# A change to a kernel

A Trainium2 kernel in raw Bass. Each change is traced through the code before it is run; then its result is given, and at the end why.

## The inputs

From the reference program:

~~~python
kernel_name = 'mk_perceiver_d2_seqx_r8_e969d4'
~~~

The reference program's inputs, by name, type and shape:

~~~text
x: float32 [16, 64, 256]
ctx_512: float32 [16, 128, 64]
L0_xattn_Wq: float32 [2048, 256]
L0_xattn_w_kc_q: float32 [16, 128, 192]
L0_xattn_w_kc_kv: float32 [16, 128, 64]
L0_xattn_W_qr: float32 [16, 192, 64]
L0_xattn_W_kr: float32 [16, 64, 64]
L0_xattn_Wo: float32 [256, 2048]
L0_attn_Wq: float32 [256, 256]
L0_attn_Wk: float32 [256, 256]
L0_attn_Wv: float32 [256, 256]
L0_attn_Wo: float32 [256, 256]
L0_ffn_SU_ug: float32 [256]
L0_ffn_SU_dp: float32 [1024]
L0_ffn_Wscale_ug: float32 [2048]
L0_ffn_Wscale_dp: float32 [256]
L0_ffn_W_up: float32 [1024, 256]
L0_ffn_W_gate: float32 [1024, 256]
L0_ffn_W_down: float32 [256, 1024]
L1_xattn_Wq: float32 [256, 256]
L1_xattn_Wkv_expand: float32 [512, 64]
L1_xattn_Wout: float32 [256, 256]
L1_attn_W_qkv: float32 [8192, 256]
L1_attn_W_z: float32 [4096, 256]
L1_attn_W_a: float32 [32, 256]
L1_attn_W_b: float32 [32, 256]
L1_attn_conv_w: float32 [8192, 4]
L1_attn_A_log: float32 [32]
L1_attn_dt_bias: float32 [32]
L1_attn_norm_w: float32 [128]
L1_attn_W_out: float32 [256, 4096]
L1_ffn_gate_w: float32 [32, 256]
L1_ffn_Wg: float32 [32, 96, 256]
L1_ffn_Wu: float32 [32, 96, 256]
L1_ffn_Wd: float32 [32, 256, 96]
~~~

## The kernel

This version passes the check below. Parts that the changes do not touch are left out, as marked.

~~~python
import numpy as np
import concourse.bass as bass
from concourse import mybir
from contextlib import ExitStack
F32 = mybir.dt.float32
ALU = mybir.AluOpType
ACT = mybir.ActivationFunctionType
AX = mybir.AxisListType
P = 128
B, S, D = 16, 64, 256
TILES = B * S // P
DC = D // P
L, DCTX = 128, 64
# ... lines 14 to 19 left out
HK, HV, DK = 16, 32, 128
# ... lines 21 to 23 left out
SUB = 16
PIECE = 4
BIG = 1e30
def shape_constants():
    cols, at = [], {}
    def put(name, a):
        a = np.asarray(a, np.float32)
        full = np.zeros((P, a.shape[1]), np.float32)
        full[:a.shape[0]] = a
        at[name] = (sum(c.shape[1] for c in cols), a.shape[1])
        cols.append(full)
    def rope(length, dim):
        inv = (np.float32(1.0) / np.float32(10000.0) ** (np.arange(0, dim, 2, dtype=np.float32) / np.float32(dim))).astype(np.float32)
        f = np.arange(length, dtype=np.float32)[:, None] * inv[None, :]
        return np.repeat(np.sin(f), 2, axis=-1), np.repeat(np.cos(f), 2, axis=-1)
    i, j = np.arange(P)[:, None], np.arange(P)[None, :]
    t, s = np.arange(P)[:, None] % S, np.arange(S)[None, :]
    put("ident", i == j)
    put("after", (i > j) & (i // S == j // S))
    had = np.array([[(-1.0) ** bin(a & b).count("1") for b in range(P)] for a in range(P)])
    put("had", had)
    put("nhad", -had)
    put("tril", t >= s)
    put("upper", t <= s)
# ... lines 48 to 54 stand in the diff
    sq, cq = rope(S, CQ)
    c0, c1, s0, s1 = cq[:, :HQ].T, cq[:, HQ:].T, sq[:, :HQ].T, sq[:, HQ:].T
    k = HQ - 64
    put("cosq", np.concatenate([np.concatenate([x, x[:k]]) for x in (c0, c1)] + [np.concatenate([c0[k:], c1[k:]])], axis=1))
    put("sinq", np.concatenate([np.concatenate([x, x[:k]]) for x in (s0, s1)] + [np.concatenate([-s0[k:], s1[k:]])], axis=1))
    sk, ck = rope(L, DCTX)
    sk = sk * np.where(np.arange(DCTX) < DCTX // 2, -1.0, 1.0)
    put("cosk", ck)
    put("sink", sk)
    put("coskT", np.concatenate([ck.T, ck.T]))
    put("sinkT", np.concatenate([sk.T, sk.T]))
    return np.concatenate(cols, axis=1), at
CONSTS, CONST_AT = shape_constants()
def build(nc, d, out):
    root = ExitStack()
    with root:
        def sb(ctx, name, shape):
            return ctx.enter_context(nc.sbuf_tensor(name, shape, F32))
        def semaphores(ctx, names, phase=""):
# ... lines 74 to 88 left out
        early = tuple(
            sb(root, name, shape) for name, shape in
            (("wkq", [P, DC * 2 * DK]), ("wv", [P, DC * 2 * DK]), ("wz", [P, DC * 2 * DK]), ("wc", [P, 2, 16]), ("wo", [P, 2, D]),
# ... lines 92 to 97 left out
        PS = root.enter_context(nc.psum_tensor("PS", [P, 8, 512], F32))
        def C(name, rows=P):
            o, n = CONST_AT[name]
            return con[0:rows, o:o + n]
# ... lines 102 to 121 left out
def phase1(nc, d, sb, semaphores, C, over, X, HT, PS, con, carrier, bn, mv, ve, rstd, hn, kvr, kvT, ctT, TTd, W2, weights, early, b1, q):
# ... lines 123 to 126 left out
    with ExitStack() as ctx:
# ... lines 128 to 143 left out
        tts = sb(ctx, "tts", [P, 2, 512])
        s = semaphores(ctx, "xa xb cons ctx ctt w0 w1 ug next zero kv kvd stats norm root turned hT cf wf cs ms ws "
# ... lines 146 to 151 left out
        with nc.Block() as block:
            @block.sync
            def _(sp):
# ... lines 155 to 159 left out
                def store(u, f):
                    sp.wait_ge(s[f"ts{f}"], u + 1)
                    for i in range(2):
                        h = 2 * u + i
                        sp.dma_start(TTd[:, f * 8:(f + 1) * 8, h:h + 1, :].rearrange("p b a s -> p b (a s)"),
                                     view(tts[64 * i:64 * i + DCTX, f, :])).then_inc(s["st0"] if f == 0 else q["st1"], 16)
# ... lines 166 to 202 left out
                sp.dma_start(X[:, 0:half, :], x[:, 0:half, :]).then_inc(s["xa"], 16)
# ... lines 204 to 228 left out
            def _(pe):
                def turn(t):
# ... lines 231 to 235 left out
                    mm.then_inc(s["turned"], 1)
# ... lines 237 to 445 left out
def phase2(nc, d, sb, semaphores, C, over, each, X, HT, PS, carrier, bn, mv, ve, rstd, hn, kvr, kvT, ctT, TTd, W2, weights, early, yA, acc, th, b1, q):
# ... lines 447 to 449 left out
    with ExitStack() as ctx:
# ... lines 451 to 479 left out
        def bank(p, k):
            return PS[:, 2 * p + k, :]
# ... lines 482 to 486 left out
        wk, wv, wz, wc, wo, nw, wab, al, dtb = early
        with nc.Block() as block:
# ... lines 489 to 500 left out
            def _(pe):
# ... lines 502 to 505 left out
                def score_x(t, b):
# ... lines 507 to 518 left out
                    for g in range(H0 // 4):
                        for r in range(2):
                            rows = slice(64 * r, 64 * r + DCTX)
# ... lines 522 to 577 left out
                def scores(t, a):
# ... lines 579 to 581 left out
                    for c in range(DC):
                        for b in range(2):
                            for r in range(2):
                                rows = slice(64 * r, 64 * r + 64)
# ... lines 586 to 604 left out
                def project_out(t, a):
                    p, n = at(t)
                    wo = aw[:, :, 3 * D:4 * D] if a == 0 else xw[:, :, D:2 * D]
# ... lines 608 to 685 left out
            def _(a):
# ... lines 687 to 744 left out
                def w_tanh(k):
                    a.wait_ge(s["w_conv"], 3 * k + 3)
                    a.activation(th[:, k % 2, :], acc[:, k % 2, :], ACT.Tanh, scale=0.5).then_inc(s["w_th"], 1)
                def keep_hadamard(t):
                    p, n = at(t)
                    a.wait_ge(s[f"fh{p}"], n + 1)
                    a.activation(qT[:, p, :, :], chunks(bank(p, 1)[:, 0:D]), ACT.Copy, scale=D ** -0.5).then_inc(s[f"fhs{p}"], 1)
                def tanh(t, b):
                    p, n = at(t)
                    a.wait_ge(s[f"ug{p}"], n * 2 + b + 1)
                    a.activation(b2[:, p, b * 512:(b + 1) * 512], bank(p, 1), ACT.Tanh, scale=0.5).then_inc(s[f"th{p}"], 1)
# ... lines 756 to 779 left out
            def _(g):
# ... lines 781 to 784 left out
                def lower(t, a):
                    p, n = at(t)
                    g.wait_ge(s[f"sm{p}"], n * 10 + a * 3 + 6)
                    g.tensor_tensor(probs(p), probs(p), each(mx[:, p, :], S), ALU.subtract).then_inc(s[f"sm{p}"], 1)
# ... lines 789 to 809 left out
            def _(v):
                def spread_x(t, b):
# ... lines 812 to 817 left out
                    v.tensor_tensor(probs_x(p, b), x, each(m, L), ALU.subtract).then_inc(s[f"sm{p}"], 1)
# ... lines 819 to 825 left out
                def residual(t, q):
                    p, n = at(t)
                    v.wait_ge(s[f"out{p}"], n * 4 + q + 1)
                    v.tensor_tensor(X[:, t, :], X[:, t, :], bank(p, q % 2)[:, 0:D], ALU.add).then_inc(s[f"res{p}"], 1)
# ... lines 830 to 840 left out
                def apply(t, q):
                    p, n = at(t)
                    if n * 4 + q:
                        v.wait_ge(s[f"turned{p}"], n * 4 + q)
                    v.wait_ge(s[f"root{p}"], n * 4 + q + 1)
                    v.tensor_scalar(hn[:, p, :], X[:, t, :], mv[:, p, 0:1], rstd[:, p, :],
                                    ALU.subtract, ALU.mult).then_inc(s[f"stats{p}"], 1)
# ... lines 848 to 880 left out
                def glu(t, b):
# ... lines 882 to 884 left out
                    v.scalar_tensor_tensor(y, b2[:, p, b * 512:(b + 1) * 512], 1.0, bank(p, 1), ALU.add, ALU.mult).then_inc(s[f"fy{p}"], 1)
                    v.wait_ge(s[f"fy{p}"], n * 4 + 2 * b + 1)
                    v.tensor_tensor(y, y, bank(p, 0), ALU.mult).then_inc(s[f"fy{p}"], 1)
# ... lines 888 to 915 left out
def phase3(nc, d, sb, semaphores, C, over, each, X, HT, PS, carrier, early, yA, acc, th, bn, mv, ve, rstd, hn, wg0):
    TK = B * S
    with ExitStack() as ctx:
        ga = sb(ctx, "ga", [P, TILES, 2 * HV])
        wk, wv, wz, wc, wo, nw, wab, al, dtb = early
# ... lines 921 to 928 left out
        t_blocks = nc.dram_tensor("t_blocks", (P, 2, SUB, SUB), F32, kind="Internal").ap()
# ... lines 930 to 936 left out
        dg = sb(ctx, "dg", [P, 2, TILES, S])
        so = sb(ctx, "so", [P, 2, TK])
        ogT = sb(ctx, "ogT", [P, 2, TK])
        z2 = sb(ctx, "z2", [P, TILES, 2, DK])
# ... lines 941 to 945 left out
        dd = sb(ctx, "dd", [P, 2, TILES])
        AT = sb(ctx, "AT", [P, 2, 2, TILES, S])
        PT = sb(ctx, "PT", [P, 2, 2, TILES, S])
        sy = sb(ctx, "sy", [P, SUB, SUB])
        ti = sb(ctx, "ti", [P, 2, SUB, SUB])
# ... lines 951 to 964 stand in the diff
        AHEAD = 3
        PLACE = (0, 3, 1, 4, 2, 5, 6, 7)
        ZB = (1, 1, 0, 1)
        LAST = HK - 1
# ... lines 969 to 977 left out
        def wide(b0):
            return PS[:, b0:b0 + 2, :].rearrange("p k n -> p (k n)")
        def bank(k):
            return PS[:, k, :].rearrange("p (n s) -> p n s", s=S)
        def pairs(c):
            return wide(2).rearrange("p (n c t) -> p n c t", c=2, t=S)[:, :, c, :]
# ... lines 984 to 991 left out
        def chain(k):
            return PS[:, k, :].rearrange("p (m a s) -> p m a s", a=2, s=SUB)
        def flat2(ap):
            return ap.rearrange("p m s -> p (m s)")
        def matrices(ap):
            return ap.rearrange("p h n s -> p (h n) s")
        def left(ap):
            return matrices(ap).rearrange("p m (a c s) -> p m a c s", a=2, c=2)[:, :, :, 0, :]
        def flat(ap):
            return ap.rearrange("p n c -> p (n c)")
        with nc.Block() as block:
            @block.sync
            def _(sp):
# ... lines 1005 to 1012 left out
                def load_out(h):
                    o = KW + VW + ZW
                    sp.dma_start(wo[:, :, :].rearrange("p c n -> p (c n)"), head(h)[:, o:o + 2 * D]).then_inc(s["oin"], 16)
                def load_taps(h):
                    sp.dma_start(wc[:, h % 2, :], head(h)[:, KW + VW + ZW + 2 * D:]).then_inc(s["cin"], 16)
                def blocks_out(h):
                    sp.wait_ge(s["av"], h * 2 + 2)
                    sp.dma_start(a_rows[:, :, :], AT[:, h % 2, :, :, :].rearrange("p h n t -> p (h n) t")).then_inc(s["d1"], 16)
                    sp.wait_ge(s["d1"], h * 16 + 16)
                    if h > 0:
                        sp.wait_ge(s["sub"], h * NS)
                    for q in range(S // SUB):
                        for b in range(2):
                            r = b * S + q * SUB
                            k = (q * 2 + b) * 2 * TILES
                            sp.dma_start(sy[k:k + 2 * TILES, :, :],
                                         a_rows[r:r + SUB, :, q * SUB:(q + 1) * SUB].rearrange("s m t -> m s t")).then_inc(s["sin"], 16)
                def blocks_in(h):
                    sp.wait_ge(s["sub"], h * NS + NS)
                    sp.dma_start(t_blocks[:, :, :, :], ti[:, :, :, :]).then_inc(s["d3"], 16)
                    sp.wait_ge(s["d3"], h * 16 + 16)
                    sp.wait_ge(s["zero"], h + 2)
                    for q in range(S // SUB):
                        for b in range(2):
                            r = b * S + q * SUB
                            k = (q * 2 + b) * 2 * TILES
                            sp.dma_start(matrices(T[r:r + SUB, :, :, :])[:, :, q * SUB:(q + 1) * SUB],
                                         t_blocks[k:k + 2 * TILES, 0, :, :].rearrange("m t s -> t m s")).then_inc(s["t16"], 16)
                    for q in range(S // SUB):
                        for b in range(2):
                            r = b * S + q * SUB
                            k = (q * 2 + b) * 2 * TILES
                            sp.dma_start(matrices(TT16[r:r + SUB, :, :, :])[:, :, q * SUB:(q + 1) * SUB],
                                         t_blocks[k:k + 2 * TILES, 1, :, :].rearrange("m t s -> t m s")).then_inc(s["u16"], 16)
                def step(j):
                    h = j + 1
                    if h + 1 < HK:
# ... lines 1050 to 1053 left out
                    if h < HK:
                        blocks_out(h)
                    if h + 1 < HK:
                        sp.wait_ge(s["pj"], h * NQ + 8)
                        load_v(h + 1)
                    if j > 0:
                        sp.wait_ge(s["wo"], j * 2)
# ... lines 1061 to 1077 left out
                sp.dma_start(wg0[:, :, :, :, :], d["moe_gu"][:, 0:PIECE, :, :, :]).then_inc(s["gin"], 16)
                for j in range(HK):
                    step(j)
                sp.wait_ge(s["gin"], 16)
            @block.tensor
            def _(pe):
                def project(h, q):
# ... lines 1085 to 1099 left out
                    elif h > 2:
                        pe.wait_ge(s["z2"], h * 4 + q - 5)
# ... lines 1102 to 1107 left out
                def project_z(j, m):
# ... lines 1109 to 1114 left out
                    elif j == 0:
                        pe.wait_ge(s["z2"], (1, 3)[m - 2])
                    elif j == LAST:
                        pe.wait_ge(s["z2"], j * 4 + max(0, m - 1))
                    elif m == 1 or m == 3:
                        pe.wait_ge(s["z2"], j * 4 + (m + 1) // 2)
# ... lines 1121 to 1128 left out
                def decay_sums(h):
                    for hv in range(2):
                        pe.wait_ge(s["gm"], h * 2 + hv + 1)
                        if hv == 0 and h == 1:
                            pe.wait_ge(s["e"], 2)
                            pe.wait_ge(s["z2"], 2)
                        elif hv == 0 and h == 2:
                            pe.wait_ge(s["gz"], 1)
                        elif hv == 0 and h > 2:
                            pe.wait_ge(s["xa"], h * 2 - 4)
                        pe.matmul(PS[:, 6 + hv, :], C("after"), flat(gm[:, hv, :, :]), start=True, stop=True).then_inc(s["dps"], 1)
                def scores(h):
                    pe.wait_ge(s["y"], h * NQ + (4 if h > 0 else 5))
                    if h > 0:
                        pe.wait_ge(s["dg"], h * 2)
                    if h > 1:
                        pe.wait_ge(s["ogs"], h * 2 - 2)
# ... lines 1146 to 1151 left out
                    if h == 1:
                        pe.wait_ge(s["vc"], 2)
# ... lines 1154 to 1159 left out
                def turn_v(h, hv):
                    pe.wait_ge(s["y"], h * NQ + 6 + 2 * hv)
                    if hv == 1:
                        pe.wait_ge(s["vc"], h * 2 + 1)
                    elif h < 2:
                        pe.wait_ge(s["av"], h * 2 + 2)
                        pe.wait_ge(s["pd"], h * 2 + 2)
                    else:
                        pe.wait_ge(s["xa"], h * 2 - 3)
# ... lines 1169 to 1227 stand in the diff
                    for n in range(TILES):
                        for b in range(2):
                            for hv in range(2):
                                w = slice(64 * b, 64 * b + S)
                                r = w if hv == 0 else slice(64 * (1 - b), 64 * (1 - b) + S)
# ... lines 1233 to 1236 left out
                def turn_out(g, hv):
                    pe.wait_ge(s[f"og{hv}"], g + 1)
                    if hv == 0:
                        if g < LAST:
                            pe.wait_ge(s["vc"], g * 2 + 4)
                        else:
                            pe.wait_ge(s["xa"], g * 2 - 1)
                    b0 = 2 if hv == 0 else 4
                    for n in range(TILES):
                        mm = pe.transpose(PS[:, b0 + n // 4, (n % 4) * P:(n % 4 + 1) * P], dl[:, hv, n, :], C("ident"))
                    mm.then_inc(s["ogt"], 1)
                def project_out(g, m):
                    if m == 0:
                        pe.wait_ge(s["ogs"], g * 2 + 2)
                        pe.wait_ge(s["wof"], g + 1)
                        if g + 2 < HK:
                            pe.wait_ge(s["av"], g * 2 + 6)
                            pe.wait_ge(s["pd"], g * 2 + 6)
                    if m == 2 and g < LAST:
                        pe.wait_ge(s["gz"], g * 2 + 3)
                    if m == 2 and g == LAST:
                        pe.wait_ge(s["xa"], g * 2)
                    for w in range(2):
                        n = 2 * m + w
                        for hv in range(2):
                            mm = pe.matmul(PS[:, wbank(m), w * D:(w + 1) * D], ogT[:, hv, n * P:(n + 1) * P], wo[:, hv, :],
                                           start=(hv == 0), stop=(hv == 1))
                    if m % 2:
                        mm.then_inc(s["wo"], 1)
                def step(j):
                    h, g = j + 1, j - 1
                    beside, tail = h < HK, g >= 0
                    if beside:
                        project(h, 0)
                    turn_v(j, 1)
                    if beside:
                        project(h, 1)
                        decay_sums(h)
                        project(h, 2)
                    if tail:
                        turn_out(g, 0)
                    if beside:
# ... lines 1279 to 1303 stand in the diff
                    if tail:
                        for m in range(4):
                            project_out(g, m)
                    if beside:
                        turn_v(h, 0)
# ... lines 1309 to 1325 left out
                def first():
                    project(1, 0)
                    turn_v(0, 1)
                    project(1, 1)
                    project_z(0, 2)
                    decay_sums(1)
                    project(1, 2)
# ... lines 1333 to 1350 stand in the diff
                    j, g = LAST, LAST - 1
                    turn_v(j, 1)
                    project_z(j, 0)
# ... lines 1354 to 1371 stand in the diff
                first()
                for j in range(1, LAST):
                    step(j)
                last()
                turn_out(LAST, 0)
# ... lines 1377 to 1380 left out
            def _(a):
                def tap(h, q):
# ... lines 1383 to 1387 left out
                    a.activation(acc[:, flows(h, q), :], PS[:, qbank(h, q), :], ACT.Copy, scale=wc[:, h % 2, 4 * c + 3:4 * c + 4]).then_inc(s["tap"], 1)
                def tanh(h, q):
                    a.wait_ge(s["conv"], nth(h, q) * 3 + 3)
                    a.activation(th[:, flows(h, q), :], acc[:, flows(h, q), :], ACT.Tanh, scale=0.5).then_inc(s["th"], 1)
                def tanh_z(j, m):
                    a.wait_ge(s["zz"], j * 4 + m + 1)
                    if j * 4 + m >= 2:
                        a.wait_ge(s["z2"], j * 4 + m - 1)
                    a.activation(thz[:, m % 2, :], PS[:, zbank(j, m), :], ACT.Tanh, scale=0.5).then_inc(s["zt"], 1)
                def decays(h):
                    for hv in range(2):
                        a.wait_ge(s["dps"], h * 2 + hv + 1)
# ... lines 1400 to 1416 stand in the diff
                        a.wait_ge(s["ms"], j * 4 - 3 + hv)
                    a.activation(so[:, hv, :], wide(obank(hv)), ACT.Square).then_inc(s["us"], 1)
                def keep_v(h, hv):
                    a.wait_ge(s["vt"], h * 2 + hv + 1)
                    if h > 0:
                        a.wait_ge(s["o"], h * 2 - 2 + hv + 1)
                    if hv == 0:
                        a.activation(flat(V[:, 0, :, :]), wide(2), ACT.Copy).then_inc(s["vc"], 1)
                    else:
                        a.activation(flat(V[64:P, 1, :, :]), wide(2)[0:64, :], ACT.Copy)
                        a.activation(flat(V[0:64, 1, :, :]), wide(2)[64:P, :], ACT.Copy).then_inc(s["vc"], 1)
                def swap_scale(h):
                    a.wait_ge(s["rr"], h * 7 + 5)
                    if h > 1:
                        a.wait_ge(s["mss"], h * 2 - 2)
                    a.activation(skx[64:P, h % 2, :], sk[0:64, h % 2, :], ACT.Copy)
                    a.activation(skx[0:64, h % 2, :], sk[64:P, h % 2, :], ACT.Copy).then_inc(s["sx"], 1)
                def scale_wo(g):
                    a.wait_ge(s["oin"], g * 16 + 16)
                    a.activation(wo[:, :, :], wo[:, :, :], ACT.Copy, scale=nw[:, :]).then_inc(s["wof"], 1)
                def keep_out(g, hv):
                    a.wait_ge(s["ogt"], g * 2 + hv + 1)
                    if g > 0:
                        a.wait_ge(s["wo"], g * 2)
                    a.activation(ogT[:, hv, :], wide(2 if hv == 0 else 4), ACT.Copy).then_inc(s["ogs"], 1)
                def step(j):
                    h, g = j + 1, j - 1
                    beside, tail = h < HK, g >= 0
                    if beside:
                        tap(h, 0)
                    keep_v(j, 1)
                    if beside:
# ... lines 1449 to 1452 left out
                        tanh(h, 1)
                    if tail:
                        keep_out(g, 0)
                    if beside:
                        tap(h, 3)
# ... lines 1458 to 1474 stand in the diff
                        tap(h, 6)
                        tanh(h, 6)
                        swap_scale(h)
                    tanh_z(j, 0)
                    if beside:
                        tap(h, 7)
                    tanh_z(j, 1)
                    if beside:
# ... lines 1483 to 1487 left out
                    if beside:
# ... lines 1489 to 1495 left out
                a.activation(ea, ea, ACT.Exp, scale=-1.0).then_inc(s["ab_a"], 1)
# ... lines 1497 to 1505 left out
                a.activation(nw[:, :], nw[:, :], ACT.Copy, scale=DK ** -0.5 / 4).then_inc(s["nws"], 1)
# ... lines 1507 to 1515 left out
                def first():
# ... lines 1517 to 1521 left out
                    decays(1)
                    tap(1, 2)
                    tanh(1, 1)
                    tanh_z(0, 3)
                    tap(1, 3)
# ... lines 1527 to 1539 stand in the diff
                    tap(1, 7)
                    tanh(1, 7)
                    for hv in range(2):
                        square_o(0, hv)
                    keep_v(1, 0)
                def last():
                    j, g = LAST, LAST - 1
                    keep_v(j, 1)
                    tanh_z(j, 0)
                    keep_out(g, 0)
# ... lines 1550 to 1560 stand in the diff
                first()
                for j in range(1, LAST):
                    step(j)
                last()
                scale_wo(LAST)
                keep_out(LAST, 0)
            @block.gpsimd
            def _(g):
                g.memset(T[:, :, :, :], 0.0).then_inc(s["zero"], 1)
                g.memset(TT16[:, :, :, :], 0.0).then_inc(s["zero"], 1)
# ... lines 1571 to 1579 left out
                def clear(j):
                    g.wait_ge(s["mt"], j * 2 + 2)
                    g.memset(T[:, :, :, :], 0.0).then_inc(s["zero"], 1)
                def factors(h):
                    par = h % 2
                    g.wait_ge(s["nm"], h + 1)
                    kh, qh = slice(0, TILES), slice(TILES, 2 * TILES)
# ... lines 1587 to 1599 left out
                    for hv in range(2):
                        g.wait_ge(s["ed"], h * 2 + hv + 1)
                        if h > 0:
                            g.wait_ge(s["pd"], h * 2)
# ... lines 1604 to 1607 left out
                def substitute(h):
                    if h > 0:
                        g.wait_ge(s["d3"], h * 16)
                    g.tensor_copy(ti[:, 0, :, :], C("eye16").rearrange("p (t s) -> p t s", s=SUB)).then_inc(s["sub"], 1)
                    g.wait_ge(s["sin"], h * 128 + 128)
                    for c in range(SUB - 1):
                        n, m = SUB - 1 - c, c + 1
                        t = tm[:, 0:n * m].rearrange("p (i k) -> p i k", k=m)
                        g.wait_ge(s["sub"], h * NS + 2 * c + 1)
                        g.tensor_tensor(t, each(sy[:, c, c + 1:SUB], m), over(ti[:, 0, c, 0:m], n), ALU.mult).then_inc(s["sub"], 1)
                        g.wait_ge(s["sub"], h * NS + 2 * c + 2)
                        g.tensor_tensor(ti[:, 0, c + 1:SUB, 0:m], ti[:, 0, c + 1:SUB, 0:m], t, ALU.subtract).then_inc(s["sub"], 1)
                    g.wait_ge(s["sub"], h * NS + NS - 1)
                    g.tensor_copy(ti[:, 1, :, :], ti[:, 0, :, :].rearrange("p t s -> p s t")).then_inc(s["sub"], 1)
                def gates(j):
                    g.wait_ge(s["ms"], j * 4 + 4)
                    g.tensor_tensor(ms[:, :, :].rearrange("p h n -> p (h n)"), ms[:, :, :].rearrange("p h n -> p (h n)"),
                                    C("mhalf")[:, 0:2 * TILES], ALU.pow).then_inc(s["fz"], 1)
                    g.wait_ge(s["fz"], j * 2 + 1)
                    g.tensor_tensor(ms[:, :, :], ms[:, :, :], over(rr[:, j % 2, TILES:2 * TILES], 2), ALU.mult).then_inc(s["fz"], 1)
                    g.wait_ge(s["fz"], j * 2 + 2)
                    for hv in range(2 if j < LAST else 1):
                        g.wait_ge(s["gz"], j * 2 + hv + 1)
                        g.tensor_tensor(dl[:, hv, :, :], dl[:, hv, :, :], each(ms[:, hv, :], DK), ALU.mult).then_inc(s[f"og{hv}"], 1)
# ... lines 1632 to 1653 left out
                for j in range(HK):
                    if j > 0:
                        gates(j - 1)
                    if j + 1 < HK:
                        factors(j + 1)
                    if j + 2 < HK:
# ... lines 1660 to 1664 left out
                    elif j + 1 < HK:
# ... lines 1666 to 1668 left out
                g.wait_ge(s["nst"], 9)
                g.tensor_tensor(rstd[:, :, 0], ve[:, :, 0], C("mhalf")[:, 0:4], ALU.pow).then_inc(s["nrt"], 1)
            @block.vector
            def _(v):
# ... lines 1673 to 1683 left out
                def silu(h, q):
                    c, f = q // 2, q % 2
                    v.wait_ge(s["th"], nth(h, q) + 1)
                    if h > 0:
                        if q == 0:
                            v.wait_ge(s["kk"], h)
                        if q == 4 or q == 6:
                            v.wait_ge(s["vt"], h * 2 - 1 + (q - 4) // 2)
# ... lines 1692 to 1694 left out
                def silu_z(j, m):
                    v.wait_ge(s["zt"], j * 4 + m + 1)
                    v.scalar_tensor_tensor(z2[:, 2 * m:2 * m + 2, :, :].rearrange("p n h c -> p (n h c)"), thz[:, m % 2, :], 1.0,
                                           PS[:, zbank(j, m), :], ALU.add, ALU.mult).then_inc(s["z2"], 1)
                def norms(h):
                    v.wait_ge(s["qq"], h + 1)
                    v.tensor_tensor(dg[:, 1, :, :], bank(4), over(C("eye"), TILES), ALU.mult).then_inc(s["dg"], 1)
                    v.wait_ge(s["kk"], h + 1)
                    v.tensor_tensor(dg[:, 0, :, :], pairs(0), over(C("eye"), TILES), ALU.mult).then_inc(s["dg"], 1)
                    if h > 0:
                        v.wait_ge(s["rr"], h * 7)
                    v.wait_ge(s["dg"], h * 2 + 2)
                    v.tensor_reduce(nm[:, :], matrices(dg[:, :, :, :]), AX.X, ALU.add).then_inc(s["nr"], 1)
                    v.wait_ge(s["nr"], h + 1)
                    v.tensor_scalar(nm[:, :], nm[:, :], 4e-12, None, ALU.max).then_inc(s["nm"], 1)
                def make_A(h, hv):
                    v.wait_ge(s["kk"], h + 1)
                    if h > 1:
                        v.wait_ge(s["mt"], h * 2 - 2)
                    v.wait_ge(s["ed"], h * 2 + hv + 1)
                    v.tensor_tensor(AT[:, h % 2, hv, :, :], pairs(0), Ed[:, hv, :, :], ALU.mult).then_inc(s["av"], 1)
# ... lines 1716 to 1728 stand in the diff
                    v.tensor_tensor(Ms[:, hv, :, :], bank(4 + hv), each(scale[:, j % 2, :], S), ALU.mult).then_inc(s["mss"], 1)
                def residual(g, m):
                    v.wait_ge(s["wo"], g * 2 + m + 1)
                    v.tensor_tensor(X[:, 4 * m:4 * m + 4, :], X[:, 4 * m:4 * m + 4, :],
                                    PS[:, wbank(2 * m):wbank(2 * m) + 2, :].rearrange("p k (w c) -> p (k w) c", w=2), ALU.add).then_inc(s["xa"], 1)
                def sum_o(hv):
                    v.tensor_reduce(ms[:, hv, :], so[:, hv, :].rearrange("p (n c) -> p n c", c=DK), AX.X, ALU.add).then_inc(s["ms"], 1)
                def gate(hv):
                    v.tensor_tensor(dl[:, hv, :, :], wide(obank(hv)).rearrange("p (n c) -> p n c", c=DK),
                                    z2[:, :, hv, :], ALU.mult).then_inc(s["gz"], 1)
                def level(j):
                    v.wait_ge(s["ms"], j * 4 + 2)
                    v.tensor_tensor(ms[:, :, :], ms[:, :, :], over(r2[:, j % 2, TILES:2 * TILES], 2), ALU.mult).then_inc(s["ms"], 1)
                    v.wait_ge(s["ms"], j * 4 + 3)
                    v.tensor_scalar(ms[:, :, :], ms[:, :, :], 1.0 / (4 * DK * DK), 1e-6, ALU.mult, ALU.add).then_inc(s["ms"], 1)
                def gates(j, tail):
                    v.wait_ge(s["us"], j * 2 + 1)
                    v.wait_ge(s["z2"], j * 4 + 4)
                    gate(0)
                    if j > 0:
                        v.wait_ge(s["fz"], j * 2)
                        v.wait_ge(s["og1"], j)
                    sum_o(0)
                    v.wait_ge(s["us"], j * 2 + 2)
# ... lines 1753 to 1757 left out
                def step(j):
                    h, g = j + 1, j - 1
                    beside, tail = h < HK, g >= 0
                    if beside:
                        conv(h, 0)
                        conv(h, 1)
                        silu(h, 0)
                        conv(h, 2)
                        silu(h, 1)
# ... lines 1767 to 1773 stand in the diff
                        silu(h, 4)
                        conv(h, 5)
                        silu(h, 5)
# ... lines 1777 to 1783 stand in the diff
                        conv(h, 7)
                        make_P(h, 0)
                        make_P(h, 1)
                    silu_z(j, 1)
                    for hv in range(2):
                        keep_M(j, hv)
                    if beside:
# ... lines 1791 to 1819 left out
                def first():
# ... lines 1821 to 1824 left out
                    conv(1, 2)
                    silu(1, 1)
                    silu_z(0, 3)
                    conv(1, 3)
                    silu(1, 2)
# ... lines 1830 to 1842 stand in the diff
                    make_P(1, 1)
                    for hv in range(2):
                        keep_M(0, hv)
                    conv(1, 7)
                    silu(1, 7)
                    gates(0, False)
                def last():
# ... lines 1850 to 1858 stand in the diff
                    residual(g, 0)
                    for hv in range(2):
                        v.wait_ge(s["us"], j * 2 + hv + 1)
                        if hv == 0:
                            v.wait_ge(s["fz"], j * 2)
# ... lines 1864 to 1867 left out
                    v.wait_ge(s["fz"], j * 2 + 2)
                    v.wait_ge(s["gz"], j * 2 + 2)
                    v.tensor_tensor(dl[:, 1, :, :], dl[:, 1, :, :], each(ms[:, 1, :], DK), ALU.mult).then_inc(s["og1"], 1)
                    residual(g, 1)
                def keep_second_out():
                    v.wait_ge(s["ogt"], LAST * 2 + 2)
                    v.wait_ge(s["wo"], LAST * 2)
                    v.tensor_copy(ogT[:, 1, :], wide(4)).then_inc(s["ogs"], 1)
                def stats(t):
                    v.bn_stats(bn[:, t, :], X[:, t, :]).then_inc(s["nst"], 1)
                    v.wait_ge(s["nst"], 2 * t + 1)
                    v.memset(carrier[:, :], 0.0)
                    v.bn_aggr(mv[:, t, :], bn[:, t, :]).then_inc(s["nst"], 1)
# ... lines 1881 to 1886 left out
                v.wait_ge(s["xa"], LAST * 2 + 1)
                for t in range(4):
                    stats(t)
                v.wait_ge(s["nst"], 8)
                v.tensor_scalar(ve[:, :, 0], mv[:, :, 1], 1e-5, None, ALU.add).then_inc(s["nst"], 1)
                residual(LAST, 1)
                v.wait_ge(s["nrt"], 1)
                for t in range(4):
                    v.tensor_scalar(hn[:, t, :], X[:, t, :], mv[:, t, 0:1], rstd[:, t, :], ALU.subtract, ALU.mult)
def phase4(nc, d, sb, semaphores, C, over, each, X, HT, PS, carrier, bn, mv, ve, rstd, hn, wg0, out):
# ... lines 1897 to 1902 left out
    with ExitStack() as ctx:
# ... lines 1904 to 1916 left out
        s = semaphores(ctx, "wsm wdn0 wdn1 " + "".join(f"wup{c} " for c in range(1, MC // PIECE))
                            + "stats root norm turned hT lgt rt le gu th y aw wt wb dn dt res stored", "p4_")
        def acc(t):
            return PS[:, HALF + t, :]
        def turned(f, t):
# ... lines 1922 to 1926 left out
        with nc.Block() as block:
            @block.sync
            def _(sp):
# ... lines 1930 to 1934 left out
                for c in range(1, MC // PIECE):
                    m = slice(c * PIECE, (c + 1) * PIECE)
                    sp.dma_start(wgu[:, (c - 1) * PIECE:c * PIECE, :, :, :], d["moe_gu"][:, m, :, :, :]).then_inc(s[f"wup{c}"], 16)
                    if c < 3:
                        m = slice((c - 1) * MC // 2, c * MC // 2)
# ... lines 1940 to 1945 left out
            def _(pe):
                def turn(f, t):
# ... lines 1948 to 1950 left out
                    for c in range(DC):
                        mm = pe.transpose(turned(f, t)[:, c * P:(c + 1) * P], hn[:, t, c * P:(c + 1) * P], C("ident"))
                    mm.then_inc(s["turned"], 1)
# ... lines 1954 to 2028 left out
            def _(a):
                def keep_hT(f, t, k):
                    n = f * HALF + t
                    a.wait_ge(s["turned"], k + 1 if f == 0 else HALF + k // 2 * 2 + 2)
                    a.activation(HT[:, :, n * P:(n + 1) * P], turned(f, t).rearrange("p (c n) -> p c n", c=DC), ACT.Copy).then_inc(s["hT"], 1)
# ... lines 2034 to 2036 left out
                def keep_weights(f):
                    a.wait_ge(s["wt"], f + 1)
                    a.activation(WB[:, f, :].rearrange("p (t n) -> p t n", t=HALF), weights(f), ACT.Copy, scale=0.5).then_inc(s["wb"], 1)
                def tanh(i):
# ... lines 2041 to 2043 left out
                    a.activation(th[:, i % 2, :], PS[:, 2 * (i % 2), :], ACT.Tanh, scale=0.5).then_inc(s["th"], 1)
# ... lines 2045 to 2147 left out
def layouts(i):
    def T(a):
# ... lines 2150 to 2152 left out
    ctx = g["ctx_512"]
# ... lines 2154 to 2177 left out
    wo = chunks(T(g["L1_attn_W_out"].T))
# ... lines 2179 to 2209 left out
~~~

## The check

Each version is built for the chip and then run in the instruction-level simulator with its race detector on. The run must end, and the outputs must be finite and agree with the reference within bounds. A version can fail by a data race, a semaphore race, a deadlock, NaN or inf, wrong values, a read of memory that it has not written, or a refusal by the build. The simulator fills memory that was never written with NaN and refuses most reads of bytes that still belong to an earlier tile. The race detector takes semaphore waits and drains, with what follows from them, as order. Queue order serves between TensorE's matmuls and transposes, except in the row-tile case below; on another engine it does not order a compute instruction's write after an earlier compute instruction's read, whatever the distance. It also counts as data races, when nothing orders them, two engines on one PSUM bank and 32-partition quadrant, reads included; two matmuls from different row tiles of one tiling mode into one bank and quadrant; and two Pool instructions in which different Q7 cores both read or both write the same 16 partitions, the cores being counted from each operand's start partition. A wait on an engine's compute instruction covers its earlier compute instructions. Most reads of SBUF or PSUM bytes last written under another tensor's name are refused, padding included.

## Change 1, to the kernel above

~~~diff
--- before.py
+++ after.py
@@ -48,7 +48,7 @@
     put("eye16", np.tile(np.eye(SUB).reshape(1, -1), (P, 1)))
     put("neg", np.where(t >= s, 0.0, -BIG))
     put("eye", t == s)
-    put("rows", np.concatenate([t // SUB == 1, t // SUB == 3, t // (2 * SUB) == 1], axis=1))
+    put("rows", np.concatenate([t // SUB == 1, t // SUB == 3, -1.0 * (t // (2 * SUB) == 1)], axis=1))
     put("head", np.arange(P)[:, None] % 64 // HD == np.arange(64 // HD)[None, :])
     put("mhalf", np.full((P, 32), -0.5))
     put("ones", np.ones((P, 1)))
@@ -951,14 +951,14 @@
         tm = sb(ctx, "tm", [P, SUB * SUB])
         T = sb(ctx, "T", [P, 2, TILES, S])
         TT16 = sb(ctx, "TT16", [P, 2, TILES, S])
-        TT = sb(ctx, "TT", [P, 2, TILES, S])
+        Zs = sb(ctx, "Zs", [P, 2, TILES, S // 2])
         Xs = sb(ctx, "Xs", [P, 2 * TILES, S // 2])
         Ms = sb(ctx, "Ms", [P, 2, TILES, S])
         V = sb(ctx, "V", [P, 2, TILES, DK])
         dl = sb(ctx, "dl", [P, 2, TILES, DK])
         ms = sb(ctx, "ms", [P, 2, TILES])
         s = semaphores(ctx, "ab_mm ab_v ab_a ab_p ab_b ab_g ab_r win vin zin cin oin nin nws pj tap conv th y zz zt z2 u16 qq kk dg nr nm rr gj gm dps e ed et av pd "
-                            "d1 sin sub d3 t16 tt tts x xs yy tu mt mss o us ms gz fz og0 og1 ogt ogs wo xa wof vt vc zero sx gin nst nrt nap", "p3_")
+                            "d1 sin sub d3 t16 x xs yy tu mt zs ct mss o us ms gz fz og0 og1 ogt ogs wo xa wof vt vc zero sx gin nst nrt nap", "p3_")
         NQ = 8
         NS = 2 * SUB
         QB = (0, 1, 0, 1, 0, 1, 0, 0)
@@ -1169,59 +1169,65 @@
                     for n in range(TILES):
                         mm = pe.transpose(PS[:, 2 + n // 4, (n % 4) * P:(n % 4 + 1) * P], y(2 + hv, 3 + hv, n * P, P)[:, 0, :], C("ident"))
                     mm.then_inc(s["vt"], 1)
-                def turn_T(j, hv):
-                    if hv == 0:
-                        pe.wait_ge(s["tu"], j * 2 + 1)
-                        if j == 0:
-                            pe.wait_ge(s["z2"], 4)
-                        if j + 1 < HK:
-                            pe.wait_ge(s["dg"], j * 2 + 3)
-                        else:
-                            pe.wait_ge(s["ogs"], j * 2)
-                    for n in range(TILES):
-                        for b in range(2):
-                            r = slice(64 * b, 64 * b + S)
-                            mm = pe.matmul(PS[r, 4 + hv, n * S:(n + 1) * S], T[r, hv, n, :], C("ident")[r, r], start=True, stop=True)
-                    mm.then_inc(s["tt"], 1)
-                def cross(j, k):
-                    if k == 4:
-                        pe.wait_ge(s["t16"], j * 128 + 128)
-                        if j + 1 < HK:
-                            pe.wait_ge(s["e"], j * 2 + 3)
-                        else:
-                            pe.wait_ge(s["xa"], j * 2 - 2)
+                def cross(j):
+                    pe.wait_ge(s["t16"], j * 128 + 128)
+                    if j + 1 < HK:
+                        pe.wait_ge(s["e"], j * 2 + 3)
+                    else:
+                        pe.wait_ge(s["xa"], j * 2 - 2)
                     for m in range(2 * TILES):
                         for b in range(2):
                             r = slice(64 * b, 64 * b + S)
-                            cols = left(T[r, :, :, :])[:, m, :, :] if k == 4 else matrices(T[r, :, :, :])[:, m, 0:2 * SUB]
-                            mm = pe.matmul(PS[r, 6, m * 2 * SUB:(m + 1) * 2 * SUB], matrices(AT[r, j % 2, :, :, :])[:, m, :], cols,
-                                           start=True, stop=True)
+                            mm = pe.matmul(PS[r, 6, m * 2 * SUB:(m + 1) * 2 * SUB], matrices(AT[r, j % 2, :, :, :])[:, m, :],
+                                           left(T[r, :, :, :])[:, m, :, :], start=True, stop=True)
                     mm.then_inc(s["x"], 1)
-                def grow(j, k):
-                    pe.wait_ge(s["xs"], j * 3 + (2 if k == 4 else 3))
-                    if k == 4:
-                        pe.wait_ge(s["u16"], j * 128 + 128)
-                        if j + 1 < HK:
-                            pe.wait_ge(s["e"], j * 2 + 4)
-                    else:
-                        pe.wait_ge(s["tts"], j * 2 + 2)
+                def grow(j):
+                    pe.wait_ge(s["xs"], j * 3 + 2)
+                    pe.wait_ge(s["u16"], j * 128 + 128)
+                    if j + 1 < HK:
+                        pe.wait_ge(s["e"], j * 2 + 4)
                     for m in range(2 * TILES):
                         for b in range(2):
                             r = slice(64 * b, 64 * b + S)
-                            turned = TT16 if k == 4 else TT
-                            mm = pe.matmul(PS[r, 7, m * 2 * SUB:(m + 1) * 2 * SUB], matrices(turned[r, :, :, :])[:, m, :], Xs[r, m, :],
+                            mm = pe.matmul(PS[r, 7, m * 2 * SUB:(m + 1) * 2 * SUB], matrices(TT16[r, :, :, :])[:, m, :], Xs[r, m, :],
                                            start=True, stop=True)
                     mm.then_inc(s["yy"], 1)
-                def mix(j, hv):
-                    if hv == 0:
-                        pe.wait_ge(s["tu"], j * 2 + 2)
-                    pe.wait_ge(s["pd"], j * 2 + hv + 1)
+                def place(hv, b):
+                    return 64 * b if hv == 0 else 64 * (1 - b)
+                def lower_cross(j):
+                    pe.wait_ge(s["tu"], j + 1)
                     for n in range(TILES):
                         for b in range(2):
-                            r = slice(64 * b, 64 * b + S)
-                            w = r if hv == 0 else slice(64 * (1 - b), 64 * (1 - b) + S)
-                            mm = pe.matmul(PS[w, 4 + hv, n * S:(n + 1) * S], T[r, hv, n, :], PT[r, j % 2, hv, n, :], start=True, stop=True)
-                    mm.then_inc(s["mt"], 1)
+                            for hv in range(2):
+                                r, w = slice(64 * b, 64 * b + S), place(hv, b)
+                                mm = pe.matmul(PS[w:w + S, 6 + hv, n * 2 * SUB:(n + 1) * 2 * SUB], AT[r, j % 2, hv, n, :], T[r, hv, n, 0:2 * SUB],
+                                               start=True, stop=True)
+                    mm.then_inc(s["x"], 1)
+                def mix(j):
+                    pe.wait_ge(s["pd"], j * 2 + 2)
+                    if j == 0:
+                        pe.wait_ge(s["z2"], 4)
+                    if j + 1 < HK:
+                        pe.wait_ge(s["dg"], j * 2 + 3)
+                    else:
+                        pe.wait_ge(s["ogs"], j * 2)
+                    for n in range(TILES):
+                        for b in range(2):
+                            for hv in range(2):
+                                r, w = slice(64 * b, 64 * b + S), place(hv, b)
+                                mm = pe.matmul(PS[w:w + S, 4 + hv, n * S:(n + 1) * S], T[r, hv, n, :], PT[r, j % 2, hv, n, :],
+                                               start=(n == 0), stop=(n == TILES - 1))
+                    mm.then_inc(s["mt"], 2)
+                def correct(j):
+                    pe.wait_ge(s["xs"], j * 3 + 3)
+                    pe.wait_ge(s["zs"], j + 1)
+                    for n in range(TILES):
+                        for b in range(2):
+                            for hv in range(2):
+                                w, m = place(hv, b), hv * TILES + n
+                                mm = pe.matmul(PS[w:w + 2 * SUB, 4 + hv, n * S + 2 * SUB:(n + 1) * S], Xs[w:w + S, m, :], Zs[w:w + S, hv, n, :],
+                                               start=False, stop=True, skip_group_check=True)
+                    mm.then_inc(s["ct"], 1)
                 def outs(j):
                     pe.wait_ge(s["mss"], j * 2 + 2)
                     pe.wait_ge(s["vc"], j * 2 + 2)
@@ -1279,25 +1285,22 @@
                         project(h, 3)
                     if tail:
                         turn_out(g, 1)
-                    cross(j, 4)
+                    cross(j)
                     if beside:
                         project(h, 4)
-                    grow(j, 4)
+                    grow(j)
                     if beside:
                         scores(h)
                         project(h, 5)
-                    turn_T(j, 0)
-                    turn_T(j, 1)
-                    cross(j, 5)
+                    lower_cross(j)
+                    mix(j)
                     if beside:
                         project(h, 6)
-                    grow(j, 5)
                     project_z(j, 0)
+                    correct(j)
                     if beside:
                         project(h, 7)
                     project_z(j, 1)
-                    for hv in range(2):
-                        mix(j, hv)
                     project_z(j, 2)
                     project_z(j, 3)
                     outs(j)
@@ -1333,18 +1336,15 @@
                     project_z(0, 3)
                     project(1, 3)
                     project(1, 4)
-                    cross(0, 4)
+                    cross(0)
                     scores(1)
-                    grow(0, 4)
+                    grow(0)
                     project(1, 5)
-                    turn_T(0, 0)
-                    turn_T(0, 1)
-                    cross(0, 5)
+                    lower_cross(0)
+                    mix(0)
                     project(1, 6)
-                    grow(0, 5)
+                    correct(0)
                     project(1, 7)
-                    for hv in range(2):
-                        mix(0, hv)
                     outs(0)
                     turn_v(1, 0)
                 def last():
@@ -1354,18 +1354,15 @@
                     turn_out(g, 0)
                     project_z(j, 1)
                     turn_out(g, 1)
-                    cross(j, 4)
+                    cross(j)
                     project_z(j, 2)
-                    grow(j, 4)
+                    grow(j)
                     project_out(g, 0)
-                    turn_T(j, 0)
-                    turn_T(j, 1)
-                    cross(j, 5)
+                    lower_cross(j)
+                    mix(j)
                     project_z(j, 3)
-                    grow(j, 5)
+                    correct(j)
                     project_out(g, 1)
-                    for hv in range(2):
-                        mix(j, hv)
                     outs(j)
                     project_out(g, 2)
                     project_out(g, 3)
@@ -1400,17 +1397,18 @@
                         if hv == 0 and h > 0:
                             a.wait_ge(s["ed"], h * 2)
                         a.activation(E[:, hv, :, :], bank(6 + hv), ACT.Exp).then_inc(s["e"], 1)
-                def keep_TT(j, hv):
-                    a.wait_ge(s["tt"], j * 2 + hv + 1)
-                    a.activation(TT[:, hv, :, :], bank(4 + hv), ACT.Copy).then_inc(s["tts"], 1)
-                def keep_X(j, k):
-                    a.wait_ge(s["x"], j * 2 + (1 if k == 4 else 2))
-                    if k == 4:
-                        for c in range(2):
-                            a.activation(Xs[:, :, c * SUB:(c + 1) * SUB], chain(6)[:, :, c, :], ACT.Copy,
-                                         scale=C("rows")[:, c:c + 1]).then_inc(s["xs"], 1)
-                    else:
-                        a.activation(flat2(Xs[:, :, :]), PS[:, 6, :], ACT.Copy, scale=C("rows")[:, 2:3]).then_inc(s["xs"], 1)
+                def keep_X(j):
+                    a.wait_ge(s["x"], j * 2 + 1)
+                    for c in range(2):
+                        a.activation(Xs[:, :, c * SUB:(c + 1) * SUB], chain(6)[:, :, c, :], ACT.Copy,
+                                     scale=C("rows")[:, c:c + 1]).then_inc(s["xs"], 1)
+                def keep_lower(j):
+                    a.wait_ge(s["x"], j * 2 + 2)
+                    a.activation(flat2(Xs[:, :, :]).rearrange("p (h n) -> p h n", h=2), PS[:, 6:8, 0:256], ACT.Copy, scale=C("rows")[:, 2:3]).then_inc(s["xs"], 1)
+                def keep_Z(j):
+                    a.wait_ge(s["mt"], j * 2 + 2)
+                    a.activation(matrices(Zs[:, :, :, :]), wide(4).rearrange("p (m s) -> p m s", s=S)[:, :, 2 * SUB:S],
+                                 ACT.Copy).then_inc(s["zs"], 1)
                 def square_o(j, hv):
                     a.wait_ge(s["o"], j * 2 + hv + 1)
                     if j > 0:
@@ -1458,17 +1456,15 @@
                         tanh(h, 2)
                     if tail:
                         keep_out(g, 1)
-                    keep_X(j, 4)
+                    keep_X(j)
                     if beside:
                         tanh(h, 3)
                         tap(h, 4)
                         tap(h, 5)
                         tanh(h, 4)
-                    for hv in range(2):
-                        keep_TT(j, hv)
-                    if beside:
                         tanh(h, 5)
-                    keep_X(j, 5)
+                    keep_lower(j)
+                    keep_Z(j)
                     if tail:
                         scale_wo(g)
                     if beside:
@@ -1527,13 +1523,12 @@
                     tanh(1, 2)
                     tap(1, 4)
                     tanh(1, 3)
-                    keep_X(0, 4)
+                    keep_X(0)
                     tanh(1, 4)
                     tap(1, 5)
-                    for hv in range(2):
-                        keep_TT(0, hv)
                     tanh(1, 5)
-                    keep_X(0, 5)
+                    keep_lower(0)
+                    keep_Z(0)
                     tap(1, 6)
                     tanh(1, 6)
                     swap_scale(1)
@@ -1550,11 +1545,10 @@
                     tanh_z(j, 1)
                     keep_out(g, 1)
                     scale_wo(g)
-                    keep_X(j, 4)
+                    keep_X(j)
                     tanh_z(j, 2)
-                    for hv in range(2):
-                        keep_TT(j, hv)
-                    keep_X(j, 5)
+                    keep_lower(j)
+                    keep_Z(j)
                     tanh_z(j, 3)
                     for hv in range(2):
                         square_o(j, hv)
@@ -1716,13 +1710,11 @@
                 def make_P(h, hv):
                     v.wait_ge(s["et"], h * 2 + hv + 1)
                     v.tensor_tensor(PT[:, h % 2, hv, :, :], pairs(1), Et[:, hv, :, :], ALU.mult).then_inc(s["pd"], 1)
-                def update(j, k):
-                    v.wait_ge(s["yy"], j * 2 + (1 if k == 4 else 2))
-                    part = left(T[:, :, :, :]) if k == 4 else matrices(T[:, :, :, :])[:, :, 0:2 * SUB]
-                    grown = chain(7) if k == 4 else PS[:, 7, :].rearrange("p (m s) -> p m s", s=2 * SUB)
-                    v.tensor_tensor(part, part, grown, ALU.subtract).then_inc(s["tu"], 1)
+                def update(j):
+                    v.wait_ge(s["yy"], j + 1)
+                    v.tensor_tensor(left(T[:, :, :, :]), left(T[:, :, :, :]), chain(7), ALU.subtract).then_inc(s["tu"], 1)
                 def keep_M(j, hv):
-                    v.wait_ge(s["mt"], j * 2 + hv + 1)
+                    v.wait_ge(s["ct"], j + 1)
                     if hv == 1:
                         v.wait_ge(s["sx"], j + 1)
                     scale = (sk, skx)[hv]
@@ -1767,7 +1759,7 @@
                         conv(h, 3)
                         silu(h, 2)
                         silu(h, 3)
-                    update(j, 4)
+                    update(j)
                     if beside:
                         conv(h, 4)
                         norms(h)
@@ -1777,7 +1769,6 @@
                         conv(h, 6)
                         make_A(h, 0)
                         make_A(h, 1)
-                    update(j, 5)
                     silu_z(j, 0)
                     if beside:
                         silu(h, 6)
@@ -1830,13 +1821,12 @@
                     silu(1, 3)
                     conv(1, 4)
                     norms(1)
-                    update(0, 4)
+                    update(0)
                     silu(1, 4)
                     conv(1, 5)
                     silu(1, 5)
                     make_A(1, 0)
                     make_A(1, 1)
-                    update(0, 5)
                     conv(1, 6)
                     silu(1, 6)
                     make_P(1, 0)
@@ -1850,9 +1840,8 @@
                     j, g = LAST, LAST - 1
                     silu_z(j, 0)
                     silu_z(j, 1)
-                    update(j, 4)
+                    update(j)
                     silu_z(j, 2)
-                    update(j, 5)
                     silu_z(j, 3)
                     for hv in range(2):
                         keep_M(j, hv)
~~~

### Trace

1. Hunks in order.
 - `rows`: third column becomes -1 on rows with t // 32 == 1.
 - Allocation: `TT` goes, `Zs` [P,2,8,32] comes. Semaphores `tt tts` go, `zs ct` come.
 - PE functions: `turn_T` goes; `cross`/`grow` keep only level 4 (banks 6, 7). `lower_cross` writes banks 6+hv, `mix` writes 4+hv and increments `mt` by 2, `correct` accumulates into 4+hv.
 - PE order in `step`, `first`, `last`.
 - ACT: `keep_TT` goes; `keep_X`, `keep_lower` (banks 6:8 to `Xs`), `keep_Z` (4, 5 to `Zs`).
 - ACT order in three places.
 - DVE: `update` once per head (`yy` and `tu` now 1 per head), `keep_M` waits `ct`. Second update removed in three places.

2. Is the algebra the same? After `update`, T holds 32-wide diagonal inverses T0, T1, and rows 32:64 of columns 0:32 stay zero from the memset. The full inverse has lower block -T1·A·T0. `mix` computes T^T·P, so the missing term sits in output rows 0:32 and equals -(A·T0)^T·(T1^T·P[32:64]). The bracket is rows 32:64 of the first `mix` result. `keep_lower` supplies A·T0 scaled by -1 on rows 32:64 and 0 elsewhere; `correct` has K=64, M=32 from `Xs[w:w+S, m, :]`. The zero rows kill rows 0:32 of `Zs`. The sign agrees with the old ALU.subtract.

3. Are columns 32:64 enough? P[i,t] is nonzero only for i <= t, the causal form of an output that sums earlier rows, so rows 32:64 are zero in columns 0:32. The lines building Et are left out, but the output meaning fixes this. `correct` writes columns n*64+32:(n+1)*64 and `keep_Z` keeps `2 * SUB:S`. They match.

4. Indices. `lower_cross` n=0, b=0, hv=1: r=0:64, w=64, bank 7 columns 0:32. `keep_lower` views `Xs` as h=2 by 256, so hv=1, n=0 lands at m=8; `correct` uses m = hv*8+n = 8 at partitions w. For n=7, hv=1: bank 7 columns 224:256, m=15. `keep_Z` views banks 4 and 5 as m=16 by 64, m=hv*8+n. Partitions for hv=1 are swapped equally in Xs, Zs and output. All 128 partitions and 16 matrices of Zs and Xs are written before reading.

5. Written bits. In `mix`, n=0 with start=True occurs once for each (b, hv), each a distinct bank and quadrant pair: (4, 0:64), (5, 64:128), (4, 64:128), (5, 0:64). The Trainium skill's PSUM page says that the start clears the bits of the whole bank on the quadrants written. So n=1..7 with start=False find clear bits and overwrite; no later start clears a sibling. Bits stay set after stop. Does a PE instruction between `mix` and `correct` start in bank 4 or 5? Those are `project(h, 6)` (QB[6]=0), `project_z(j, 0)` (ZB[0]=1), and in `last` `project_z(j, 3)`. `zbank` is left out, yet only the j=0 case shows waits for odd places, and all j=0 z projections precede. Accumulation then adds onto the mix value. ACT's read does not alter bits.

6. Row tiles. In `mix`, hv=1, bank 5 partitions 64:128 come from row tile 0; `correct` writes 64:96 there from rows 64:128. Could these overlap? `correct` waits `zs` j+1, which `keep_Z` raises after `mt` 2j+2, on the last mix matmul. Closed by semaphores. Likewise `lower_cross` hv=1 writes bank 7 crosswise after `grow` wrote it straight: `pe.wait_ge(s["tu"], j + 1)` follows `yy`. Inside `correct`, each quadrant has one row tile.

7. Bank handovers. `mix(j)` into banks 4 and 5: the norms read is covered by `dg` 2j+3, turn_out's copy by `ogs` (scores waits h*2-2 = 2j, last waits 2j itself), first-head z by `z2` 4. Bank 6 before `lower_cross`: keep_X's read precedes grow via `xs` 3j+2, then tu. Bank 7: E's read closed by `e` 2j+4 in grow; at LAST by `xa` in cross. After: `correct` waits xs 3j+3, so any later PE write to 6 or 7 (project_out, decay_sums) follows keep_lower's read. `keep_M` waits `ct`, so DVE reads 4, 5 after PE and ACT are finished.
 In `last`, `project_out(g, 0)` precedes lower_cross; `wbank` is left out. The old code also wrote banks 6 and 7 after it and before `residual(g, 0)`, so its banks are disjoint from those.

8. SBUF reuse. `Xs`: keep_lower waits x 2j+2, PE having passed grow with its yy and tu. keep_X(j+1) waits x 2j+3, issued after correct(j), and a wait on an engine's compute instruction covers its earlier compute instructions. `Zs`: keep_Z(j+1) waits mt 2j+4, after correct(j). `AT`: make_A(h) waits mt 2h-2, which covers mix(h-2) and the earlier lower_cross. `PT`: make_P(h) follows keep_M(h-2) on DVE, which waited ct. `T`: clear waits mt 2j+2; correct does not read T. `TT16`: the DMA waits `zero` h+2, after that clear.

9. Counts. x: 2 per head; cross gives 2j+1, lower_cross 2j+2. xs: 2+1 per head. yy, tu, zs, ct: one each. mt: +2 at once, so 2j+2 waits hold; the odd value no longer has a printed waiter. A compute increment of 2 is unusual: the Trainium skill's constraint list names compute increments of 1. No printed message refuses 2, and the raw method takes a count. It remains a risk.

10. Deadlock, step j=1, h=2. PE: grow, scores, project 5, lower_cross (tu 2), mix (pd 4, dg 5), project 6, z0, correct (xs 6, zs 2). ACT: tanh 5, keep_lower, keep_Z, tap 6. DVE: update, conv 4, norms, silu 4, conv 5, silu 5, conv 6. tanh 5 needs conv 5, which needs tap 5, issued before it. conv 6 needs tap 6, after keep_Z, which needs mix; pd 4 comes from the previous DVE step and dg 5 from norms, before conv 6. No cycle.
 j=0: mix needs z2 4, from silu_z(0,3) before update; conv 6 comes after. keep_M(0) waits ct, and correct needs nothing past keep_Z. Last, j=15: mix needs ogs 30, from keep_out(g,1) before keep_X; project_z 3 needs z2 62 from silu_z(15,1), before update; tanh_z 3 follows keep_Z. No cycle.

11. Legality. Operands at partitions 0 or 64, K=64, M=32, fp32; the output stays within one bank. ACT reads PSUM over two banks and writes SBUF at equal partitions. `skip_group_check=True` covers the reopened group. SBUF shrinks by 2 KiB per partition. The -1.0 column joins bool columns into floats.

12. Weighing: no fault was found on the printed lines. The riskiest access is `correct` accumulating into bank 5 from another row tile than mix, closed by `pe.wait_ge(s["zs"], j + 1)`. Residual risks are the increment of 2, the group check on mix, and unseen users of `tu` or `rows`. The forecast is a pass.

Verdict before the run: it passes the check (chance of passing: 84 in 100).

### Result

The version passed the check. It also gave the right result on a Trainium2 chip.

## Why change 1 passed

A near version failed with a data race:

~~~text
PsumBankConflict: PSUM bank conflict (core 0): PE WRITE(PS) and the earlier PE WRITE(PS) both use PSUM bank 6, partitions 64-95, and nothing orders them: the earlier instruction is PE instruction #1910 and engine PE is only synchronized with PE instructions through #1906. PSUM collision: two Tensor Engine matmuls from different row tiles (stationary operands at SBUF partitions 0 and 64, tiling mode 64x64) write the same PSUM bank quadrant (partitions 64-127 and 64-127) without ordering. The PE array runs different row tiles of one tiling mode concurrently; on trn2 this is NRT error 1004 (PSUM_COLLISION) at 4 or more fp32 columns per matmul and silently wrong sums at 1-2 columns.
[cut]
~~~

From that version to this one:

~~~diff
--- before.py
+++ after.py
@@ -1200,6 +1200,6 @@
                         for b in range(2):
                             for hv in range(2):
-                                r, w, m = slice(64 * b, 64 * b + S), place(hv, b), hv * TILES + n
-                                mm = pe.matmul(PS[w:w + S, 6, m * 2 * SUB:(m + 1) * 2 * SUB], AT[r, j % 2, hv, n, :], T[r, hv, n, 0:2 * SUB],
+                                r, w = slice(64 * b, 64 * b + S), place(hv, b)
+                                mm = pe.matmul(PS[w:w + S, 6 + hv, n * 2 * SUB:(n + 1) * 2 * SUB], AT[r, j % 2, hv, n, :], T[r, hv, n, 0:2 * SUB],
                                                start=True, stop=True)
                     mm.then_inc(s["x"], 1)
@@ -1217,5 +1217,5 @@
                                 r, w = slice(64 * b, 64 * b + S), place(hv, b)
                                 mm = pe.matmul(PS[w:w + S, 4 + hv, n * S:(n + 1) * S], T[r, hv, n, :], PT[r, j % 2, hv, n, :],
-                                               start=True, stop=True)
+                                               start=(n == 0), stop=(n == TILES - 1))
                     mm.then_inc(s["mt"], 2)
                 def correct(j):
@@ -1227,5 +1227,5 @@
                                 w, m = place(hv, b), hv * TILES + n
                                 mm = pe.matmul(PS[w:w + 2 * SUB, 4 + hv, n * S + 2 * SUB:(n + 1) * S], Xs[w:w + S, m, :], Zs[w:w + S, hv, n, :],
-                                               start=False, stop=True)
+                                               start=False, stop=True, skip_group_check=True)
                     mm.then_inc(s["ct"], 1)
                 def outs(j):
@@ -1405,5 +1405,5 @@
                 def keep_lower(j):
                     a.wait_ge(s["x"], j * 2 + 2)
-                    a.activation(flat2(Xs[:, :, :]), PS[:, 6, :], ACT.Copy, scale=C("rows")[:, 2:3]).then_inc(s["xs"], 1)
+                    a.activation(flat2(Xs[:, :, :]).rearrange("p (h n) -> p h n", h=2), PS[:, 6:8, 0:256], ACT.Copy, scale=C("rows")[:, 2:3]).then_inc(s["xs"], 1)
                 def keep_Z(j):
                     a.wait_ge(s["mt"], j * 2 + 2)
~~~

The likeliest place to break is `lower_cross`. It issues 32 matmuls with no wait among them, and `place` sends hv=1 output to the opposite partition half. With `PS[w:w + S, 6 + hv, ...]`, bank 6 gets rows 0 on partitions 0:64 and rows 64 on 64:128. Bank 7 gets rows 64 on 0:64 and rows 0 on 64:128. Each bank and quadrant therefore sees one row tile.

The near version wrote both hv into bank 6. The first hv=1 product (b=0, rows 0) and the next one (b=1, hv=0, rows 64) then both write partitions 64:128, at different columns. This is likely the pair in the message, which names operands at "SBUF partitions 0 and 64", quadrants 64-127 and no order past #1906. `keep_lower` follows the split by reading `PS[:, 6:8, 0:256]`, and m = hv * TILES + n still holds in `Xs`.

The rule comes from the message and the PSUM page: different row tiles of one tiling mode must not write one bank and quadrant unordered. The PSUM page gives error 1004 at 4 or more fp32 columns; here there are 32. The kernel before the change kept `cross` on matching partition halves in bank 6 and the crossed `mix` on `4 + hv`. This version also gave the right result on a chip; the near version's chip run is not run.

The trace in hindsight. The forecast was right. Step 4 set down the deciding placement (hv=1 in bank 7), and step 6 treated row tiles between instructions and inside `correct`. Neither stated that the matmuls inside `lower_cross` meet no second row tile in a quadrant, and step 12 ranked `correct` riskiest, not the near version's spot.

Step 11 is false if it covers all new matmuls: "K=64, M=32" holds for `correct`; `lower_cross` and `mix` have 64 stationary columns.

Steps 5 and 7 inferred the left-out `zbank` and `wbank`; step 3 inferred the causal shape of P from the output meaning, the Et lines being left out. The result settles the doubts on `mm.then_inc(s["mt"], 2)`, on the group check and on unseen users of `tu` and `rows`.

To carry over. When a tiled matmul loop crosses row halves to other output partitions, list for each bank and quadrant which stationary start partitions write it in one tiling mode without a wait or an explicit drain between; there must be one, even if the columns differ.
